# First-phase transposes of the normalised activations moved from TensorE plus a ScalarE copy to DMA transposes on the sync queue, with the tile loads rescheduled around them

A Trainium2 kernel in raw Bass, reviewed for correctness before it was run.

## The reference

~~~python
import numpy as np
import jax
import jax.numpy as jnp
def _softmax(x, axis=-1):
    return jax.nn.softmax(x, axis=axis)
def _gelu(x):
    return jax.nn.gelu(x, approximate=True)
def _silu(x):
    return jax.nn.silu(x)
def _sigmoid(x):
    return jax.nn.sigmoid(x)
def _layernorm(x, axis=-1, eps=1e-05):
    m = jnp.mean(x, axis=axis, keepdims=True)
    v = jnp.var(x, axis=axis, keepdims=True)
    return (x - m) / jnp.sqrt(v + eps)
def _scatter_add(tgt, idx, src, axis=0):
    return tgt.at[idx].add(src)
def _segment_sum(src, seg, n):
    return jax.ops.segment_sum(src, seg, n)
kernel_name = 'mk_sandwich_d1_jaxref_r2_9a5a61'
def setup_inputs(seed: int=0):
    np.random.seed(seed)
    _w = jnp.asarray
    def _L0_attn_setup():
        import jax, jax.numpy as jnp
        import numpy as np
        HEADS = 16
        key = jax.random.key(seed)
        k1, k2, k3 = jax.random.split(key, 3)
        B, N, C = (4, 2048, 512)
        x = jax.random.normal(k1, (B, N, C), dtype=jnp.float32)
        w_qkv = jax.random.normal(k2, (3 * C, C), dtype=jnp.float32) * C ** (-0.5)
        w_proj = jax.random.normal(k3, (C, C), dtype=jnp.float32) * C ** (-0.5)
        b_proj = jnp.zeros((C,), dtype=jnp.float32)
        return {'x': x, 'w_qkv': w_qkv, 'w_proj': w_proj, 'b_proj': b_proj}
    _L0_attn_in = _L0_attn_setup()
    def _L0_ffn_setup():
        import jax, jax.numpy as jnp
        import numpy as np
        from jax import lax
        H, DK, DV, N_EXP, CHUNK = (8, 64, 64, 4, 64)
        LORA, GATE_LR = (64, 16)
        NORMALIZER = 16.0
        EPS = 1e-05
        def chunk_gla(q, k, v, gk, C=CHUNK):
            L, h, dk = q.shape
            dv = v.shape[-1]
            nc = L // C
            qc, kc, vc, gc = (t.reshape(nc, C, h, -1) for t in (q, k, v, gk))
            g = jnp.cumsum(gc, axis=1)
            g_last = g[:, -1]
            qg = qc * jnp.exp(g)
            kg = kc * jnp.exp(-g)
            A = jnp.einsum('cthd,cshd->chts', qg, kg)
            A = A * jnp.tril(jnp.ones((C, C), q.dtype))
            o_intra = jnp.einsum('chts,cshe->cthe', A, vc)
            k_out = kc * jnp.exp(g_last[:, None] - g)
            chunk_kv = jnp.einsum('cthd,cthe->chde', k_out, vc)
            decay = jnp.exp(g_last)
            def step(S, inp):
                kv, dec, qg_c = inp
                o_inter = jnp.einsum('thd,hde->the', qg_c, S)
                return (S * dec[..., None] + kv, o_inter)
            S0 = jnp.zeros((h, dk, dv), q.dtype)
            _, o_inter = lax.scan(step, S0, (chunk_kv, decay, qg))
            return (o_intra + o_inter).reshape(L, h, dv)
        key = jax.random.key(seed)
        ks = jax.random.split(key, 20)
        B, L, Dh = (1, 2048, 512)
        KD, VD = (H * DK, H * DV)
        w = lambda i, shape: jax.random.normal(ks[i], shape, jnp.float32) * 0.02
        return {'x': jax.random.normal(ks[0], (B, L, Dh), jnp.float32), 'Wq': w(1, (Dh, KD)), 'Wk': w(2, (Dh, KD)), 'Wv': w(3, (Dh, VD)), 'Wqa': w(4, (Dh, LORA)), 'Wqb': w(5, (LORA, KD)), 'Wka': w(6, (Dh, LORA)), 'Wkb': w(7, (LORA, KD)), 'Wg1a': w(8, (Dh, GATE_LR)), 'Wg1b': w(9, (GATE_LR, KD)), 'bg1': jnp.zeros((KD,), jnp.float32), 'Wg2a': w(10, (Dh, GATE_LR)), 'Wg2b': w(11, (GATE_LR, KD)), 'bg2': jnp.zeros((KD,), jnp.float32), 'We': w(12, (Dh, N_EXP)), 'Wga': w(13, (Dh, LORA)), 'Wgb': w(14, (LORA, VD)), 'norm_w': jnp.ones((DV,), jnp.float32), 'Wo': w(15, (VD, Dh))}
    _L0_ffn_in = _L0_ffn_setup()
    _d = {'L0_attn_x': _L0_attn_in['x'], 'L0_attn_w_qkv': _L0_attn_in['w_qkv'], 'L0_attn_w_proj': _L0_attn_in['w_proj'], 'L0_attn_b_proj': _L0_attn_in['b_proj'], 'L0_ffn_Wq': _L0_ffn_in['Wq'], 'L0_ffn_Wk': _L0_ffn_in['Wk'], 'L0_ffn_Wv': _L0_ffn_in['Wv'], 'L0_ffn_Wqa': _L0_ffn_in['Wqa'], 'L0_ffn_Wqb': _L0_ffn_in['Wqb'], 'L0_ffn_Wka': _L0_ffn_in['Wka'], 'L0_ffn_Wkb': _L0_ffn_in['Wkb'], 'L0_ffn_Wg1a': _L0_ffn_in['Wg1a'], 'L0_ffn_Wg1b': _L0_ffn_in['Wg1b'], 'L0_ffn_bg1': _L0_ffn_in['bg1'], 'L0_ffn_Wg2a': _L0_ffn_in['Wg2a'], 'L0_ffn_Wg2b': _L0_ffn_in['Wg2b'], 'L0_ffn_bg2': _L0_ffn_in['bg2'], 'L0_ffn_We': _L0_ffn_in['We'], 'L0_ffn_Wga': _L0_ffn_in['Wga'], 'L0_ffn_Wgb': _L0_ffn_in['Wgb'], 'L0_ffn_norm_w': _L0_ffn_in['norm_w'], 'L0_ffn_Wo': _L0_ffn_in['Wo']}
    _x0 = _d['L0_attn_x']
    _d['L0_attn_x'] = jax.random.normal(jax.random.fold_in(jax.random.key(seed), 1), (2, 4096, 512), dtype=_x0.dtype)
    del _x0
    return _d
def reference(L0_attn_x, L0_attn_w_qkv, L0_attn_w_proj, L0_attn_b_proj, L0_ffn_Wq, L0_ffn_Wk, L0_ffn_Wv, L0_ffn_Wqa, L0_ffn_Wqb, L0_ffn_Wka, L0_ffn_Wkb, L0_ffn_Wg1a, L0_ffn_Wg1b, L0_ffn_bg1, L0_ffn_Wg2a, L0_ffn_Wg2b, L0_ffn_bg2, L0_ffn_We, L0_ffn_Wga, L0_ffn_Wgb, L0_ffn_norm_w, L0_ffn_Wo):
    def _L0_attn_ref(x, w_qkv, w_proj, b_proj):
        import jax, jax.numpy as jnp
        import numpy as np
        HEADS = 16
        B, N, C = x.shape
        H = HEADS
        D = C // H
        qkv = x @ w_qkv.T
        q, k, v = jnp.split(qkv, 3, axis=-1)
        def to_bhdn(t):
            return t.reshape(B, N, H, D).transpose(0, 2, 3, 1)
        q = jax.nn.relu(to_bhdn(q))
        k = jax.nn.relu(to_bhdn(k))
        v = to_bhdn(v)
        eps = jnp.finfo(q.dtype).eps
        ksum = k.sum(axis=-1)
        z = 1.0 / (jnp.einsum('bhd,bhdn->bhn', ksum, q) + eps)
        context = jnp.einsum('bhdn,bhen->bhde', v, k)
        out = jnp.einsum('bhde,bhen->bhdn', context, q)
        out = out * z[:, :, None, :]
        out = out.transpose(0, 3, 1, 2).reshape(B, N, C)
        return out @ w_proj.T + b_proj
    def _L0_ffn_ref(x, Wq, Wk, Wv, Wqa, Wqb, Wka, Wkb, Wg1a, Wg1b, bg1, Wg2a, Wg2b, bg2, We, Wga, Wgb, norm_w, Wo):
        import jax, jax.numpy as jnp
        import numpy as np
        from jax import lax
        H, DK, DV, N_EXP, CHUNK = (8, 64, 64, 4, 64)
        LORA, GATE_LR = (64, 16)
        NORMALIZER = 16.0
        EPS = 1e-05
        def chunk_gla(q, k, v, gk, C=CHUNK):
            L, h, dk = q.shape
            dv = v.shape[-1]
            nc = L // C
            qc, kc, vc, gc = (t.reshape(nc, C, h, -1) for t in (q, k, v, gk))
            g = jnp.cumsum(gc, axis=1)
            g_last = g[:, -1]
            qg = qc * jnp.exp(g)
            kg = kc * jnp.exp(-g)
            A = jnp.einsum('cthd,cshd->chts', qg, kg)
            A = A * jnp.tril(jnp.ones((C, C), q.dtype))
            o_intra = jnp.einsum('chts,cshe->cthe', A, vc)
            k_out = kc * jnp.exp(g_last[:, None] - g)
            chunk_kv = jnp.einsum('cthd,cthe->chde', k_out, vc)
            decay = jnp.exp(g_last)
            def step(S, inp):
                kv, dec, qg_c = inp
                o_inter = jnp.einsum('thd,hde->the', qg_c, S)
                return (S * dec[..., None] + kv, o_inter)
            S0 = jnp.zeros((h, dk, dv), q.dtype)
            _, o_inter = lax.scan(step, S0, (chunk_kv, decay, qg))
            return (o_intra + o_inter).reshape(L, h, dv)
        B, L, Dh = x.shape
        scale = DK ** (-0.5)
        q1 = (x @ Wq).reshape(B, L, H, DK) * scale
        k1 = (x @ Wk).reshape(B, L, H, DK)
        v = (x @ Wv).reshape(B, L, H, DV)
        q2 = (x @ Wqa @ Wqb).reshape(B, L, H, DK) * scale
        k2 = jax.nn.softmax((x @ Wka @ Wkb).reshape(B, L, H, DK), axis=-1)
        gk1 = (jax.nn.log_sigmoid(x @ Wg1a @ Wg1b + bg1) / NORMALIZER).reshape(B, L, H, DK)
        gk2 = (jax.nn.log_sigmoid(x @ Wg2a @ Wg2b + bg2) / NORMALIZER).reshape(B, L, H, DK)
        e = jax.nn.softmax(x @ We, axis=-1)
        _, idx = lax.top_k(e, 1)
        mask = jax.nn.one_hot(idx, N_EXP, dtype=x.dtype).sum(-2)
        rw = e * mask
        fac = jnp.swapaxes(rw, 1, 2)[:, :, :, None, None]
        mfac = jnp.swapaxes(mask, 1, 2)[:, :, :, None, None]
        q_e = q2[:, None] * fac
        k_e = k2[:, None] * fac
        gk_e = gk2[:, None] * mfac
        gla_b = jax.vmap(chunk_gla)
        o_dense = gla_b(q1, k1, v, gk1)
        gla_be = jax.vmap(jax.vmap(chunk_gla, in_axes=(0, 0, None, 0)))
        o_sparse = gla_be(q_e, k_e, v, gk_e).sum(axis=1)
        o = o_dense + o_sparse
        g = (x @ Wga @ Wgb).reshape(B, L, H, DV)
        o = o * lax.rsqrt(jnp.mean(o * o, axis=-1, keepdims=True) + EPS) * norm_w
        o = o * (g * jax.nn.sigmoid(g))
        return o.reshape(B, L, H * DV) @ Wo
    x = L0_attn_x
    x = x + _layernorm(_L0_attn_ref(_layernorm(x, axis=-1), L0_attn_w_qkv, L0_attn_w_proj, L0_attn_b_proj), axis=-1)
    x = x + _layernorm(_L0_ffn_ref(_layernorm(x, axis=-1), L0_ffn_Wq, L0_ffn_Wk, L0_ffn_Wv, L0_ffn_Wqa, L0_ffn_Wqb, L0_ffn_Wka, L0_ffn_Wkb, L0_ffn_Wg1a, L0_ffn_Wg1b, L0_ffn_bg1, L0_ffn_Wg2a, L0_ffn_Wg2b, L0_ffn_bg2, L0_ffn_We, L0_ffn_Wga, L0_ffn_Wgb, L0_ffn_norm_w, L0_ffn_Wo), axis=-1)
    return x
_drawn_inputs = setup_inputs
def setup_inputs(seed=0):
    import zlib
    import numpy as np
    out = dict(_drawn_inputs(seed))
    spreads = {'L0_attn_b_proj': (0.0, 0.1),
     'L0_ffn_bg1': (0.0, 0.1),
     'L0_ffn_bg2': (0.0, 0.8),
     'L0_ffn_norm_w': (1.0, 0.2)}
    factors = {'L0_ffn_Wqa': 8.0,
     'L0_ffn_Wqb': 8.0,
     'L0_ffn_Wka': 8.0,
     'L0_ffn_Wkb': 8.0,
     'L0_ffn_Wg2a': 8.0,
     'L0_ffn_Wg2b': 8.0,
     'L0_ffn_We': 8.0,
     'L0_ffn_Wg1a': 3.699,
     'L0_ffn_Wg1b': 3.988}
    for name, (base, spread) in spreads.items():
        noise = np.random.default_rng([zlib.crc32(name.encode()), seed]).standard_normal(out[name].shape)
        drawn = base * np.exp(spread * noise) if base else spread * noise
        out[name] = jnp.asarray(drawn.astype(out[name].dtype))
    for name, factor in factors.items():
        out[name] = (out[name] * factor).astype(out[name].dtype)
    return out
~~~

## The kernel before

This version passed the check below.

Parts that the change does not touch are left out, as marked.

~~~python
import concourse.bass as bass
from concourse import mybir
from contextlib import ExitStack
BATCH, SEQ, C = 2, 4096, 512
P = 128
KT = C // P
TILES = SEQ // P
GT = 4
GROUPS = TILES // GT
ALL = BATCH * TILES
ALL_GROUPS = BATCH * GROUPS
H1, D1 = 16, 32
H2, D2 = 8, 64
PAIRS = H2 // 2
NEXP = 4
REGION = 13060
PATHS = 1 + NEXP
LORA, GLR = 64, 16
ROW_G, ROW_ONE = LORA, LORA + 2 * GLR
HALF = P // 2
NORMALIZER = 16.0
EPS = 1e-5
EPS_Z = 1.1920928955078125e-07
MIX_BANKS = ((4, 5, 6, 7), (1, 2, 3, 4))
W_SCALE = 64.0
QZ_SCALE = 64.0
TINY = 1e-30
LS_SCALE = 16.0
S_SCALE = 8.0
LOW_SCALE = 1.0 / (W_SCALE * S_SCALE)
REGION2 = 13056
ACT_SET_LN_EXP = 6
CONSTS = {}
# ... lines 34 to 39 left out
N_CONSTS = _at
L_COLS = 2 * P + NEXP
def sandwich_kernel(nc, x_d, wqkv_d, wproj_d, bproj_d, wb_d, wl_d, ws_d, wo_d, nw_d, consts_d, out_d):
    f32, f16 = mybir.dt.float32, mybir.dt.float16
    ALU = mybir.AluOpType
    ACT = mybir.ActivationFunctionType
    X = mybir.AxisListType.X
    q_d = nc.dram_tensor("q_cols", [BATCH * TILES, P, KT * P], f32, kind="Internal").ap()
# ... lines 48 to 52 left out
    with ExitStack() as ctx:
        def sb(name, *shape, dt=f32):
            return ctx.enter_context(nc.sbuf_tensor(name, [P, *shape], dt))
# ... lines 56 to 64 left out
        eps_scaled = sb("eps_scaled", 1)
        ident16 = sb("ident16", P, dt=f16)
        def const(name):
            a, b = CONSTS[name]
# ... lines 69 to 78 left out
        def cut(*shape, own=0, dt=f32):
# ... lines 80 to 90 left out
            return a.rearrange(f"p ({' '.join(names)}) -> p {' '.join(names)}", **dict(zip(names, shape)))
        xn8 = cut(2 * GT, 2 * C, dt=f16)
        xT4 = cut(2, 2, KT, GT * P, dt=f16)
        q4 = cut(GT, KT, P)
        xf = cut(C)
# ... lines 96 to 119 left out
        xr = cut(2, C, own=1)
        loaded_at = max(cursor[1], KT * 3 * C + KT * L_COLS + 5 * C)
        cursor[1] = loaded_at
        xb, qb, ob = cut(2, C, own=1), cut(2, KT, P, own=1), cut(2, C, own=1)
# ... lines 124 to 147 left out
        eps_z, eps_y = sb("eps_z", 1), sb("eps_y", 1)
        ss = sb("ss", 3, 1)
        xmean, wsum = sb("xmean", 2, 1), sb("wsum", KT)
        lnv = sb("lnv", 3, 1)
        rstd = sb("rstd", 3, 1)
        lnv1, rstd1 = sb("lnv1", 1), sb("rstd1", 1)
        st1, mv1 = sb("st1", 6), sb("mv1", 2)
        ones = sb("ones", 1)
        lmax, ldiff, lexp, lsum, rr, rq = sb("lmax", 1), sb("ldiff", 4), sb("lexp", 4), sb("lsum", 1), sb("rr", 1), sb("rq", 1)
        lscore, lab, m4, hm = sb("lscore", 4), sb("lab", 1), sb("m4", 2, 4), sb("hm", NEXP, 2, dt=f16)
        kmax, ksum, krec, kfac = sb("kmax", H2), sb("ksum", H2), sb("krec", H2), sb("kfac", H2)
        oms, oln, ors = sb("oms", H2), sb("oln", H2), sb("ors", H2)
        psum = ctx.enter_context(nc.psum_tensor("psum", [P, 8, 512], f32))
        bank = [psum[:, i, :] for i in range(8)]
        bank16 = [x.bitcast(f16) for x in bank]
        sems = {}
        def S(name):
            if name not in sems:
                sems[name] = ctx.enter_context(nc.semaphore(name))
            return sems[name]
        CREDITS = {
            "scalar": ["xT4_full", "kh_ok", "q_read", "xh_ok",
                       "xnT_ok", "low1_ok", "labi_ok", "lexp_ok", "abs_ok", "ex_ok", "ln_ok", "sig_ok",
                       "v_ok", "ke_ok", "e1_ok", "e2_ok", "exs_ok", "q1T_ok", "k1T_ok", "q2T_ok", "k2T_ok",
                       "osq_ok", "ogT_ok", "z_ok", "xc_ok", "xnh_ok", "x1m_ok"],
            "vector": ["xn8_ok", "xf_ok", "kl_ok", "low_ok", "x1_ok", "xn_ok", "am1_ok", "am2_ok", "carry1_ok", "carry_ok", "ldiff_ok",
                       "same_ok", "osum_ok", "ls_ok", "lsl_ok", "sil_ok", "kd_ok", "k1g_ok", "q1g_ok", "q2g_ok",
                       "qz_ok", "on_ok", "og_ok", "out_ok", "hm_ok"],
            "tensor": ["xT4_pe", "q_pe", "k_pe", "moment_pe", "y_pe", "tr_pe", "a_pe", "t_pe", "u_pe", "low_pe",
                       "ix_pe", "inter_pe", "rx_pe", "route_pe", "g_pe", "o_pe", "k2_pe", "q1_pe", "q2_pe", "cum1_pe", "cum_pe", "sum_pe",
                       "den_pe", "og_pe", "wo_pe", "v_pe"],
            "gpsimd": ["kacc_ok", "am_ok", "vm_ok", "kr_ok", "k2g_ok", "state_ok"],
        }
        for names in CREDITS.values():
            for name in names:
                S(name)
        def cur(n):
            return n + 2
        def prev(n):
            return n + 1
        def loads(n, p):
            return (n - p) * 8 + 16
        def wait_alone(eng, sem, value):
            eng.wait_ge(sem, value)
            eng.nop(nofuse=True)
        def whole(ap):
            return ap.rearrange("p a b -> p (a b)")
        block = ctx.enter_context(nc.Block())
        @block.sync
        def _(sp):
            def load_tile(u, slot):
                sp.dma_start(x4[:, slot, :], x_t[bass.ds(u, 1), :, :].rearrange("a p c -> (a p) c")).then_inc(S(f"x4{slot}_in"), 16)
            def load(j, p):
                sp.dma_start(xb[:, p, :], x_p[bass.ds(j, 1), p, :, :].rearrange("a p c -> (a p) c")).then_inc(S(f"xb{p}_in"), 16)
                sp.dma_start(qb[:, p, :, :].rearrange("p a b -> p (a b)"),
                             q_p[bass.ds(j, 1), p, :, :].rearrange("a p c -> (a p) c")).then_inc(S(f"qb{p}_in"), 16)
            def store(j, p):
                wait_alone(sp, S("out_ok"), cur(j * 2 + p))
                sp.dma_start(out_p[bass.ds(j, 1), p, :, :].rearrange("a p c -> (a p) c"), ob[:, p, :]).then_inc(S(f"out{p}"), 16)
            sp.dma_start(cst[:, :], consts_d).then_inc(S("consts_in"), 16)
            for k in range(KT):
                sp.dma_start(w_in[:, k, :], wqkv_d[:, k, 0:2 * C]).then_inc(S(f"wqk{k}_in"), 16)
            for name in ("q4_out", "out0", "out1"):
                sp.sem_inc(S(name), 1)
            for t in range(GT):
                load_tile(t, t)
            wait_alone(sp, S("xf_ok"), cur(0))
            load_tile(GT, 0)
            with sp.Fori(0, ALL_GROUPS - 2) as g:
                for t in range(1, GT + 1):
                    wait_alone(sp, S("xf_ok"), cur(g * GT + t))
                    load_tile(g * GT + t + GT, t % GT)
            for t in range(1, GT):
                wait_alone(sp, S("xf_ok"), cur((ALL_GROUPS - 2) * GT + t))
                load_tile((ALL_GROUPS - 1) * GT + t, t)
            wait_alone(sp, S("q4_out"), 16 * GT * ALL_GROUPS + 1)
            for p in range(2):
                load(0, p)
            for p in range(2):
                wait_alone(sp, S("x1_ok"), 2 + p)
                wait_alone(sp, S("qz_ok"), 2 + p)
                load(1, p)
            with sp.Fori(2, ALL // 2) as j:
                for p in range(2):
                    wait_alone(sp, S("x1_ok"), j * 2 + p)
                    wait_alone(sp, S("qz_ok"), j * 2 + p)
                    load(j, p)
                    store(j - 2, p)
            for p in range(2):
                store(ALL // 2 - 2, p)
            for p in range(2):
                wait_alone(sp, S(f"out{p}"), BATCH * (TILES // 2 * 16) + 1)
        @block.tensor
        def _(pe):
            mm = nc.tensor.matmul
            for name in CREDITS["tensor"]:
                pe.sem_inc(S(name), 1)
            pe.wait_ge(S("setup"), 1)
# ... lines 246 to 249 left out
            def den(n, p, b, ahead=True, back=True):
                pe.wait_ge(S(f"qb{p}_in"), loads(n, p))
                if back:
                    pe.wait_ge(S("sel_ok"), (n - 2) * 4 + 4)
# ... lines 254 to 258 left out
            def y_mm(n, b):
                pe.wait_ge(S("qz_ok"), cur(n))
                mm(bank[0], ones16[:, :], bias16[:, :], start=True, stop=False)
                for g in range(KT):
                    last = mm3(bank[0], lambda x: qz16[:, x, g, :], lambda x: mix[b][:, x, g, :], False, g == KT - 1)
                last.then_inc(S("y_pe"), 1)
            def xn_transpose(n, again):
                pe.wait_ge(S("xn_ok"), cur(n))
# ... lines 267 to 269 left out
                for g in range(KT):
                    for part in range(2):
                        at = (part * KT + g) * P
                        last = nc.tensor.transpose(bank16[7][:, at:at + P], xn[:, part, g * P:(g + 1) * P], ident16[:, :])
                last.then_inc(S("t_pe"), 1)
            def low_rank(n):
                pe.wait_ge(S("xnT_ok"), cur(n))
                for part in range(2):
                    for g in range(KT):
                        last = mm3(bank[7][:, part * P:(part + 1) * P], lambda x: wl[:, x, g, part * P:(part + 1) * P],
                            lambda x: xnT[:, x, g, :], g == 0, g == KT - 1)
                last.then_inc(S("low_pe"), 1)
            def route(n):
                pe.wait_ge(S("am1_ok"), prev(n))
# ... lines 284 to 349 left out
            def transposes(n):
                pe.wait_ge(S("sil_ok"), cur(n))
                for src, where, ready in ((q1g, 5, "q1g_ok"), (k1g, 2, "k1g_ok"), (q2g, 4, "q2g_ok"), (k2g, 6, "k2g_ok")):
                    pe.wait_ge(S(ready), cur(n))
                    for g in range(PAIRS):
                        last = nc.tensor.transpose(bank[where][:, g * P:(g + 1) * P], src[:, g * P:(g + 1) * P], ident)
                    last.then_inc(S("tr_pe"), 1)
            def scores(n, path):
                kT, qT, where, k_ready, q_ready = ((k1T, q1T, (2, 5), "k1T_ok", "q1T_ok"), (k2T, q2T, (4, 6), "k2T_ok", "q2T_ok"))[path]
                pe.wait_ge(S(q_ready), cur(n))
                pe.wait_ge(S(k_ready), cur(n))
                for pr in range(PAIRS):
                    for odd in range(2):
                        h = slice(odd * D2, odd * D2 + D2)
                        last = mm(bank[where[odd]][:, pr * P:(pr + 1) * P], kT[h, pr, :], qT[h, pr, :], start=True, stop=True)
                last.then_inc(S("a_pe"), 1)
            def state_products(n, p, ahead):
                pe.wait_ge(S("vm_ok"), cur(n))
# ... lines 368 to 376 left out
                for pr in range(PAIRS):
                    for odd in range(2):
                        h = 2 * pr + odd
                        last = mm(psum[odd * D2:odd * D2 + D2, 3 * (pr // 2), (pr % 2) * 256:(pr % 2) * 256 + 256],
                                  k2g[:, h * D2:(h + 1) * D2], vm[:, :, h * D2:(h + 1) * D2], start=True, stop=True)
                last.then_inc(S("u_pe"), 1)
            by_row = bank[7].rearrange("p (f o r d) -> p f o r d", f=2, o=2, r=2)
            def inter(n, front):
# ... lines 385 to 390 left out
                for half in (1, 0):
                    if half == 0 and front:
                        pe.wait_ge(S("v_ok"), cur(n + 1))
                    for r in range(2):
# ... lines 395 to 415 left out
            def og_transpose(n, back):
# ... lines 417 to 419 left out
                for g in range(KT):
                    for part in range(2):
                        at = (part * KT + g) * P
                        last = nc.tensor.transpose(bank16[7][:, at:at + P], og16[:, part, g * P:(g + 1) * P], ident16[:, :])
                last.then_inc(S("og_pe"), 1)
            def out_mm(n):
# ... lines 426 to 445 left out
                if front:
                    project_q1(n)
                if tail:
                    og_transpose(t, back)
                if front:
                    project_q2(n)
                    cumulate(n, back)
                if tail:
                    out_mm(t)
                if front:
                    half_sums(n)
                if ahead:
                    y_mm(n + 1, b)
                if front:
                    transposes(n)
                    state_products(n, p, ahead)
                    scores(n, 0)
                if ahead:
                    xn_transpose(n + 1, back)
                if front:
                    scores(n, 1)
            def transpose4(g, p, t):
                u = g * GT + t
                pe.wait_ge(S("xn8_ok"), cur(u))
                pe.wait_ge(S("xT4_full"), g * GT + max(t, 1))
                for k in range(KT):
                    for part in range(2):
                        at = (part * KT + k) * P
                        last = nc.tensor.transpose(bank16[t % 2][:, at:at + P],
                                                   xn8[:, p * GT + t, part * C + k * P:part * C + (k + 1) * P], ident16[:, :])
                last.then_inc(S("xT4_pe"), 1)
            def keys(g, p, t):
                u = g * GT + t
                pe.wait_ge(S("xT4_full"), cur(u))
                pe.wait_ge(S("kl_ok"), prev(u))
                for k in range(KT):
                    last = mm3(bank[2], lambda x: xT4[:, p, x, k, t * P:(t + 1) * P], lambda x: wqk[:, x, k, C:2 * C],
                               k == 0, k == KT - 1)
                last.then_inc(S("k_pe"), 1)
            def queries(g, p, m):
                if m == 0:
                    pe.wait_ge(S("xT4_full"), g * GT + GT + 1)
                pe.wait_ge(S("q_read"), g * KT + m + 1)
                for k in range(KT):
                    last = mm3(bank[3], lambda x: wqk[:, x, k, m * P:(m + 1) * P], lambda x: xT4[:, p, x, k, :],
                               k == 0, k == KT - 1)
                last.then_inc(S("q_pe"), 1)
            def moments(g, p, t, first, final):
                pe.wait_ge(S("kl_ok"), cur(g * GT + t))
                if first and g > 0:
                    pe.wait_ge(S("moment_ok"), 2)
                for j in range(KT):
                    for x, y_, begins, ends in ((0, 0, True, False), (0, 1, False, False), (1, 0, False, True)):
                        last = mm(bank[4 + j], xn8[:, p * GT + t, x * C + j * P:x * C + (j + 1) * P], k16[:, y_, :],
                                  start=first and begins, stop=final and ends, skip_group_check=True)
                last.then_inc(S("moment_pe"), 1)
            def group(g, p, first=False, final=False, ahead=True):
                for t in range(GT):
                    keys(g, p, t)
                    if ahead:
                        transpose4(g + 1, 1 - p, t)
                    queries(g, p, t)
                    moments(g, p, t, first and t == 0, final and t == GT - 1)
            def key_sums(b):
                if b == 0:
                    pe.wait_ge(S("kacc_ok"), cur(ALL - 1))
                for g in range(KT):
                    for x in range(2):
                        last = mm(bank[0][:, b * KT + g:b * KT + g + 1], kacc[b][:, x, g * P:(g + 1) * P], ones[:, :],
                                  start=(x == 0), stop=(x == 1))
                last.then_inc(S("ksum_pe"), 1)
            def context(b):
                pe.wait_ge(S("moment_ok"), b * 2 + 2)
                pe.wait_ge(S("wv_in"), 16)
                for g in range(KT):
                    for j in range(KT):
                        last = mm(bank[1 + b][:, g * P:(g + 1) * P], wv[:, j, g * P:(g + 1) * P], moment[b][:, j, g * P:(g + 1) * P],
                                  start=(j == 0), stop=(j == KT - 1))
                last.then_inc(S("ctx_pe"), 1)
            def mixing(b):
                pe.wait_ge(S("ctx_ok"), (6, 8)[b])
                pe.wait_ge(S("wproj_ok"), 1)
                if b == 0:
                    pe.wait_ge(S("moment_ok"), 2 * BATCH)
                else:
                    pe.wait_ge(S("mix_f_ok"), KT)
                for g in range(KT):
                    mm(bank[MIX_BANKS[b][g]], ctxT[b][:, g, :], wproj[:, g, :], start=True, stop=True).then_inc(S("mix_pe"), 1)
            for t in range(GT):
                transpose4(0, 0, t)
            group(0, 0, first=True)
            with pe.Fori(1, GROUPS - 1, 2) as g:
                group(g, 1)
                group(g + 1, 0)
            group(GROUPS - 1, 1, final=True)
            group(GROUPS, 0, first=True)
            with pe.Fori(GROUPS + 1, ALL_GROUPS - 1, 2) as g:
                group(g, 1)
                group(g + 1, 0)
            group(ALL_GROUPS - 1, 1, final=True, ahead=False)
            key_sums(0)
            key_sums(1)
            context(0)
            mixing(0)
            den(0, 0, 0, ahead=False, back=False)
            context(1)
            pe.wait_ge(S("mix_ok"), 2)
            y_mm(0, 0)
            mixing(1)
            xn_transpose(0, again=False)
            pe.wait_ge(S("mix_f_ok"), 2 * KT)
            step(0, 0, 0, back=False, tail=False)
            step(1, 1, 0, tail=False)
            with pe.Fori(2, TILES - 2, 2) as n:
                step(n, 0, 0)
                step(n + 1, 1, 0)
            step(TILES - 2, 0, 0)
            pe.wait_ge(S("mix1_ok"), 2)
            step(TILES - 1, 1, 1)
            with pe.Fori(TILES, ALL - 2, 2) as n:
                step(n, 0, 1)
                step(n + 1, 1, 1)
# ... lines 568 to 572 left out
        def _(act):
# ... lines 574 to 578 left out
            for k in range(KT):
                act.wait_ge(S(f"wqk{k}_in"), 16)
                ac(wqk[:, 0, k, :], w_in[:, k, :], ACT.Copy, scale=W_SCALE).then_inc(S("wqk_high"), 1)
            act.wait_ge(S("setup"), 1)
            def rstd_of(n, k, src, eps):
# ... lines 584 to 588 left out
            def to_cols(n, dst, where, k, done):
                act.wait_ge(S("tr_pe"), n * 4 + 2 + k)
                ac(dst.rearrange("p a b -> p (a b)"), bank[where], ACT.Copy).then_inc(S(done), 1)
            def ahead_centre(n, p):
                act.wait_ge(S(f"xb{p}_in"), loads(n, p))
                ac(junk[:, :], xb[:, p, :], ACT.Copy, scale=1.0 / C, accum_out=xmean[:, p, :]).then_inc(S("xmean_ok"), 1)
                act.wait_ge(S("xmean_ok"), n + 1)
                ac(xb[:, p, :], xb[:, p, :], ACT.Identity, bias=xmean[:, p, :], scale=-1.0).then_inc(S("xc_ok"), 1)
            def ahead_norm1(n):
                act.wait_ge(S("y_pe"), cur(n))
                rstd_of(n, 0, bank[0], eps_y)
            def ahead_norm2(n, p):
                act.wait_ge(S("x1_ok"), cur(n))
                rstd_of(n, 1, x1[:, p, :], zero_eps)
                act.wait_ge(S("rstd1"), n + 1)
                act.wait_ge(S("t_pe"), prev(n))
                ac(xn[:, 0], x1[:, p, :], ACT.Copy, scale=rstd[:, 1, :]).then_inc(S("xnh_ok"), 1)
            def ahead_full(n, p):
                act.wait_ge(S("t_pe"), cur(n))
                act.wait_ge(S("q1_pe"), prev(n))
                ac(xnT.rearrange("p x a b -> p (x a b)"), bank16[7], ACT.Copy).then_inc(S("xnT_ok"), 1)
            def front_residual(n, p, again):
                if again:
# ... lines 612 to 618 left out
            def front_low(n):
                act.wait_ge(S("low_pe"), cur(n))
                act.wait_ge(S("q2_pe"), prev(n))
                up, down = slice(0, LORA), slice(LORA, P)
                parts = bank[7][:, 0:2 * P].rearrange("p (x c) -> p x c", x=2)
                ac(low[up, 0:4:2, :], parts[up], ACT.Copy, scale=LOW_SCALE)
                ac(low[down, 1, :], parts[down, 0, :], ACT.Identity, bias=one_rows[down, :], scale=LOW_SCALE)
                ac(low[down, 3, :], parts[down, 1, :], ACT.Copy, scale=LOW_SCALE).then_inc(S("low1_ok"), 1)
            def front_label(n):
                act.wait_ge(S("lab_ok"), n + 1)
                act.wait_ge(S("rx_pe"), prev(n))
                ac(lab_i[:, :], ident16[:, :], ACT.Copy, scale=lab[:, :]).then_inc(S("labi_ok"), 1)
            def front_router(n):
                act.wait_ge(S("ldiff_ok"), cur(n))
                ac(lexp[:, :], ldiff[:, :], ACT.Exp, scale=1.0 / W_SCALE, accum_out=lsum[:, :]).then_inc(S("lexp_ok"), 1)
            def front_gates(n, part):
                if part == 1:
                    act.wait_ge(S("abs_ok"), cur(n))
                    ac(gch, gch, ACT.Exp, scale=-1.0).then_inc(S("ex_ok"), 1)
# ... lines 638 to 643 left out
            def front_sig_high(n):
                act.wait_ge(S("ls_ok"), cur(n))
                ac(ls16[:, 0].rearrange("p a b -> p (a b)"), logsig[:, 0:2, :].rearrange("p a b -> p (a b)"), ACT.Copy,
                   scale=LS_SCALE).then_inc(S("lsh_ok"), 1)
            def front_sig(n):
                ac(logsig[:, 2, :], logsig[:, 2, :], ACT.Exp).then_inc(S("sig_ok"), 1)
            def front_v(n, p):
                act.wait_ge(S("v_pe"), cur(n))
                ac(v[:, p, :], bank[1], ACT.Copy, scale=1.0 / W_SCALE).then_inc(S("v_ok"), 1)
            def front_ke(n):
                act.wait_ge(S("kd_ok"), cur(n))
                ac(kd, kd, ACT.Exp).then_inc(S("ke_ok"), 1)
            def front_exps(n):
                act.wait_ge(S("cum1_pe"), cur(n))
                act.wait_ge(S("tr_pe"), n * 4 + 1)
                act.wait_ge(S("u_pe"), prev(n))
                ac(ep1, bank[1], ACT.Exp, scale=1.0 / LS_SCALE)
                ac(em1, bank[1], ACT.Exp, scale=-1.0 / LS_SCALE).then_inc(S("e1_ok"), 1)
# ... lines 662 to 669 left out
            def front_transposed(n):
                act.wait_ge(S("inter_pe"), prev(n))
                act.wait_ge(S("a_pe"), n * 2 + 1)
                to_cols(n, q1T, 5, 0, "q1T_ok")
                to_cols(n, k1T, 2, 1, "k1T_ok")
# ... lines 675 to 686 left out
            def back_og(n):
                act.wait_ge(S("og_pe"), cur(n))
                act.wait_ge(S("wo_pe"), prev(n))
                ac(ogT[:, :, :, :].rearrange("p x a b -> p (x a b)"), bank16[7], ACT.Copy).then_inc(S("ogT_ok"), 1)
            def back_norm3(n):
                act.wait_ge(S("wo_pe"), cur(n))
# ... lines 693 to 717 left out
                    back_norm3(t)
                if front:
                    front_exs(n, p)
                if ahead:
                    ahead_centre(n + 1, 1 - p)
                    ahead_norm1(n + 1)
                if front:
                    front_transposed(n)
                if ahead:
                    ahead_norm2(n + 1, 1 - p)
                if front:
                    front_transposed2(n)
                if ahead:
                    ahead_full(n + 1, 1 - p)
                if front:
                    front_residual(n, p, tail)
            def norm_tile(u):
                act.wait_ge(S("xmv_ok"), u + 1)
                ac(lnv1[:, :], mv1[:, 1:2], ACT.Ln, bias=zero_eps[:, :]).then_inc(S("xlnv_ok"), 1)
                act.wait_ge(S("xlnv_ok"), u + 1)
                ac(rstd1[:, :], lnv1[:, :], ACT.Exp, scale=-0.5).then_inc(S("xrstd_ok"), 1)
            def full4(g, p, t):
                act.wait_ge(S("xT4_pe"), cur(g * GT + t))
                ac(xT4[:, p, :, :, t * P:(t + 1) * P].rearrange("p x k c -> p (x k) c"),
                   bank16[t % 2].rearrange("p (k c) -> p k c", k=2 * KT), ACT.Copy).then_inc(S("xT4_full"), 1)
            def key_high(u):
                act.wait_ge(S("k_pe"), cur(u))
                act.wait_ge(S("moment_pe"), prev(u))
                act.wait_ge(S("kacc_ok"), prev(u))
                ac(k16[:, 0, :], bank[2], ACT.Relu).then_inc(S("kh_ok"), 1)
            def query(g, m):
                if m == 0:
                    act.wait_ge(S("q4_out"), g * (16 * GT) + 1)
                act.wait_ge(S("q_pe"), g * KT + m + 2)
                ac(q4[:, :, m, :], bank[3].rearrange("p (t c) -> p t c", t=GT), ACT.Relu,
                   scale=1.0 / W_SCALE).then_inc(S("q_read"), 1)
            def high(u, slot, moments_before=None):
                act.wait_ge(S("xf_ok"), cur(u))
                if moments_before is not None:
                    act.wait_ge(S("moment_pe"), prev(moments_before))
                ac(xn8[:, slot, 0:C], xf, ACT.Copy).then_inc(S("xh_ok"), 1)
            def store_q(g):
                wait_alone(act, S("q_read"), g * KT + KT + 1)
                for t in range(GT):
                    act.dma_start(q_g[bass.ds(g, 1), t, :, :].rearrange("a p c -> (a p) c"),
                                  q4[:, t, :, :].rearrange("p a b -> p (a b)")).then_inc(S("q4_out"), 16)
            def group(g, p, ahead=True, more=True):
                for t in range(GT):
                    next_p, next_t = (1 - p, t + 1) if t < GT - 1 else (p, 0)
                    go = more if t == GT - 1 else ahead
                    now = g * GT + t
                    if go:
                        norm_tile(now + GT + 1)
                    key_high(now)
                    if ahead:
                        full4(g + 1, 1 - p, t)
                    if go:
                        high(now + GT + 1, next_p * GT + next_t, now)
                    query(g, t)
                store_q(g)
            def keep_moments(b):
                act.wait_ge(S("moment_pe"), cur(b * TILES + TILES - 1))
                act.wait_ge(S("late_split"), 1)
                for j in range(2):
                    last = ac(moment[b][:, j, :], bank[4 + j], ACT.Copy)
                last.then_inc(S("moment_ok"), 1)
            def mixed(b):
                act.wait_ge(S("ctx_ok"), (6, 8)[b])
                for g in range(KT):
                    act.wait_ge(S("mix_pe"), b * KT + g + 1)
                    ac(mix_f[:, b, g, :], bank[MIX_BANKS[b][g]], ACT.Copy, scale=rk[:, b, g:g + 1]).then_inc(S("mix_f_ok"), 1)
            for t in range(GT + 1):
                norm_tile(t)
                high(t, t)
                if t < GT:
                    full4(0, 0, t)
            with act.Fori(0, GROUPS, 2) as g:
                group(g, 0)
                group(g + 1, 1)
            keep_moments(0)
            with act.Fori(GROUPS, ALL_GROUPS - 2, 2) as g:
                group(g, 0)
                group(g + 1, 1)
            group(ALL_GROUPS - 2, 0, more=False)
            group(ALL_GROUPS - 1, 1, ahead=False, more=False)
            keep_moments(1)
            mixed(0)
            ahead_z(0)
            ahead_centre(0, 0)
            ahead_norm1(0)
            mixed(1)
            ahead_norm2(0, 0)
            ahead_full(0, 0)
            step(0, 0, back=False, tail=False)
            step(1, 1, tail=False)
            with act.Fori(2, ALL - 2, 2) as n:
                step(n, 0)
                step(n + 1, 1)
# ... lines 816 to 824 left out
        def _(pool):
# ... lines 826 to 901 left out
            def front_vm(n, p):
                pool.wait_ge(S("v_ok"), cur(n))
                pool.wait_ge(S("hm_ok"), cur(n))
                wait_alone(pool, S("u_pe"), prev(n))
                for e in range(NEXP):
                    last = nc.gpsimd.tensor_scalar(vm[:, e, :], v[:, p, :], m4[:, p, e:e + 1], 1.0, ALU.mult, ALU.mult)
# ... lines 908 to 952 left out
            step(0, 0, back=False)
            with pool.Fori(1, ALL - 1, 2) as n:
                step(n, 1)
                step(n + 1, 0)
# ... lines 957 to 959 left out
        def _(dve):
# ... lines 961 to 968 left out
            dve.wait_ge(S("consts_in"), 16)
            ve.tensor_copy(ident16[:, :], ident)
            ve.memset(ones16[:, :], 1.0)
            ve.memset(ones[:, :], 1.0)
            ve.tensor_copy(centred16[:, :], centred)
            ve.tensor_copy(halves16[:, :], halves)
            for k in range(KT):
                dve.wait_ge(S(f"wqk{k}_in"), 16)
                dve.wait_ge(S("wqk_high"), k + 1)
                last = ve.scalar_tensor_tensor(wqk[:, 1, k, :], w_in[:, k, :], W_SCALE, wqk[:, 0, k, :], ALU.mult, ALU.subtract)
# ... lines 979 to 998 left out
            def back_masks(n):
                dve.wait_ge(S("a_pe"), n * 2 + 2)
                dve.wait_ge(S("o_pe"), prev(n))
                for odd in range(2):
# ... lines 1003 to 1005 left out
            def back_masks2(n):
                dve.wait_ge(S("a_pe"), n * 2 + 3)
                dve.wait_ge(S("am_ok"), prev(n))
                for odd in range(2):
# ... lines 1010 to 1012 left out
            def back_carry1(n, reset):
                dve.wait_ge(S("u_pe"), cur(n))
                dve.wait_ge(S("state_ok"), cur(n))
                if reset:
# ... lines 1017 to 1131 left out
            def ahead_qz_split(n):
                dve.wait_ge(S("qzf_ok"), n + 1)
                dve.wait_ge(S("y_pe"), prev(n))
                split(n, qz16.rearrange("p x a b -> p x (a b)"), qz[:, :], "qzh_ok", "qz_ok")
            def back_norm(n):
# ... lines 1137 to 1202 left out
            def tile_stats(g, t):
                u = g * GT + t
                dve.wait_ge(S(f"x4{t}_in"), g * 16 + 16)
                ve.bn_stats(st1[:, :], x4[:, t, :]).then_inc(S("xst_ok"), 1)
                wait_alone(dve, S("xst_ok"), u + 1)
                ve.bn_aggr(mv1[:, :], st1[:, :]).then_inc(S("xmv_ok"), 1)
            def tile_normed(g, p, t):
                u = g * GT + t
                dve.wait_ge(S("xrstd_ok"), u + 1)
                ve.tensor_scalar(xf, x4[:, t, :], mv1[:, 0:1], rstd1[:, :], ALU.subtract, ALU.mult).then_inc(S("xf_ok"), 1)
                dve.wait_ge(S("xf_ok"), cur(u))
                dve.wait_ge(S("xh_ok"), cur(u))
                ve.tensor_tensor(xn8[:, p * GT + t, C:2 * C], xf, xn8[:, p * GT + t, 0:C], ALU.subtract).then_inc(S("xn8_ok"), 1)
            def key_low(u):
                dve.wait_ge(S("kh_ok"), cur(u))
                ve.scalar_tensor_tensor(k16[:, 1, :], bank[2], 0.0, k16[:, 0, :], ALU.max, ALU.subtract).then_inc(S("kl_ok"), 1)
            def group(g, p, ahead=True, more=True):
                for t in range(GT):
                    now = g * GT + t
                    next_g, next_p, next_t = (g + 1, 1 - p, t + 1) if t < GT - 1 else (g + 2, p, 0)
                    go = more if t == GT - 1 else ahead
                    if go:
                        tile_stats(next_g, next_t)
# ... lines 1226 to 1228 left out
            def keep_moments(b):
                dve.wait_ge(S("moment_pe"), cur(b * TILES + TILES - 1))
                dve.wait_ge(S("late_split"), 1)
                for j in range(2, KT):
                    last = ve.tensor_copy(moment[b][:, j, :], bank[4 + j])
                last.then_inc(S("moment_ok"), 1)
            def key_totals():
# ... lines 1236 to 1238 left out
                key_blocks(0)
                ve.tensor_scalar(flat(ksum_q[:, :, :]), flat(ksum_c[:, :, :]), TINY, QZ_SCALE, ALU.max, ALU.mult).then_inc(S("ctx_ok"), 1)
                ve.tensor_scalar(flat(rk[:, :, :]), flat(ksum_c[:, :, :]), TINY, None, ALU.max).then_inc(S("ctx_ok"), 1)
                dve.wait_ge(S("ctx_ok"), 4)
                ve.reciprocal(flat(rk[:, :, :]), flat(rk[:, :, :])).then_inc(S("ctx_ok"), 1)
# ... lines 1244 to 1254 left out
            tile_normed(1, 1, 0)
            with dve.Fori(0, GROUPS, 2) as g:
                group(g, 0)
                group(g + 1, 1)
            keep_moments(0)
            with dve.Fori(GROUPS, ALL_GROUPS - 2, 2) as g:
                group(g, 0)
                group(g + 1, 1)
            group(ALL_GROUPS - 2, 0, more=False)
            group(ALL_GROUPS - 1, 1, ahead=False, more=False)
            keep_moments(1)
            key_totals()
# ... lines 1267 to 1283 left out
            step(1, 1, 0, tail=False)
            with dve.Fori(2, TILES - 2, 2) as n:
                step(n, 0, 0)
                step(n + 1, 1, 0)
# ... lines 1288 to 1290 left out
            step(TILES + 1, 1, 1)
            with dve.Fori(TILES + 2, ALL - 2, 2) as n:
                step(n, 0, 1)
                step(n + 1, 1, 1)
# ... lines 1295 to 1298 left out
def layouts(i):
    import numpy as np
    def tiles(w):
        return np.ascontiguousarray(w.reshape(w.shape[0] // P, P, w.shape[1]).transpose(1, 0, 2))
# ... lines 1303 to 1333 left out
    return {
# ... lines 1335 to 1342 left out
        "nw": np.ascontiguousarray(np.tile(a["L0_ffn_norm_w"], 2)[:, None]),
        "consts": cst,
    }
def kernel(**inputs):
# ... lines 1347 to 1351 left out
    args = [nc.dram_tensor(f"{n}_in", a.shape, mybir.dt.from_np(a.dtype), kind="ExternalInput").ap() for n, a in arrays.items()]
    out = nc.dram_tensor("out_rows", (BATCH * SEQ, C), mybir.dt.float32, kind="ExternalOutput").ap()
# ... lines 1354 to 1357 left out
~~~

## The change

The first phase needs each normalised tile in `xn8` (high and low fp16 halves) transposed into `xT4` for the key and query matmuls. The change drops the PE transposes into banks 0 and 1 and the ScalarE copy out of them. SP now issues one `dma_start_transpose` per tile, between the loads of the next group. TensorE and ScalarE lose that work, and `xT4`, double-buffered by group parity, is filled ahead of the matmuls.

~~~diff
--- before.py
+++ after.py
@@ -165,16 +165,16 @@
             if name not in sems:
                 sems[name] = ctx.enter_context(nc.semaphore(name))
             return sems[name]
         CREDITS = {
-            "scalar": ["xT4_full", "kh_ok", "q_read", "xh_ok",
+            "scalar": ["kh_ok", "q_read", "xh_ok",
                        "xnT_ok", "low1_ok", "labi_ok", "lexp_ok", "abs_ok", "ex_ok", "ln_ok", "sig_ok",
                        "v_ok", "ke_ok", "e1_ok", "e2_ok", "exs_ok", "q1T_ok", "k1T_ok", "q2T_ok", "k2T_ok",
                        "osq_ok", "ogT_ok", "z_ok", "xc_ok", "xnh_ok", "x1m_ok"],
             "vector": ["xn8_ok", "xf_ok", "kl_ok", "low_ok", "x1_ok", "xn_ok", "am1_ok", "am2_ok", "carry1_ok", "carry_ok", "ldiff_ok",
                        "same_ok", "osum_ok", "ls_ok", "lsl_ok", "sil_ok", "kd_ok", "k1g_ok", "q1g_ok", "q2g_ok",
                        "qz_ok", "on_ok", "og_ok", "out_ok", "hm_ok"],
-            "tensor": ["xT4_pe", "q_pe", "k_pe", "moment_pe", "y_pe", "tr_pe", "a_pe", "t_pe", "u_pe", "low_pe",
+            "tensor": ["q_pe", "k_pe", "moment_pe", "y_pe", "tr_pe", "a_pe", "t_pe", "u_pe", "low_pe",
                        "ix_pe", "inter_pe", "rx_pe", "route_pe", "g_pe", "o_pe", "k2_pe", "q1_pe", "q2_pe", "cum1_pe", "cum_pe", "sum_pe",
                        "den_pe", "og_pe", "wo_pe", "v_pe"],
             "gpsimd": ["kacc_ok", "am_ok", "vm_ok", "kr_ok", "k2g_ok", "state_ok"],
         }
@@ -208,19 +208,29 @@
             for k in range(KT):
                 sp.dma_start(w_in[:, k, :], wqkv_d[:, k, 0:2 * C]).then_inc(S(f"wqk{k}_in"), 16)
             for name in ("q4_out", "out0", "out1"):
                 sp.sem_inc(S(name), 1)
+            def turn_tile(g, p, t):
+                wait_alone(sp, S("xn8_ok"), cur(g * GT + t))
+                sp.dma_start_transpose(xT4[:, p, :, :, t * P:(t + 1) * P].rearrange("p x k c -> p (x k) c"),
+                                       xn8[:, p * GT + t, :]).then_inc(S(f"xT{t}_in"), 16)
+            def turn_group(g, p, busy=True, more=True):
+                for t in range(GT):
+                    wait_alone(sp, S("xf_ok"), cur(g * GT + t))
+                    if more:
+                        load_tile((g + 1) * GT + t, t)
+                    if t == 0 and busy:
+                        wait_alone(sp, S("q_pe"), (g - 1) * KT + 1)
+                    turn_tile(g, p, t)
             for t in range(GT):
                 load_tile(t, t)
-            wait_alone(sp, S("xf_ok"), cur(0))
-            load_tile(GT, 0)
-            with sp.Fori(0, ALL_GROUPS - 2) as g:
-                for t in range(1, GT + 1):
-                    wait_alone(sp, S("xf_ok"), cur(g * GT + t))
-                    load_tile(g * GT + t + GT, t % GT)
-            for t in range(1, GT):
-                wait_alone(sp, S("xf_ok"), cur((ALL_GROUPS - 2) * GT + t))
-                load_tile((ALL_GROUPS - 1) * GT + t, t)
+            turn_group(0, 0, busy=False)
+            turn_group(1, 1, busy=False)
+            with sp.Fori(2, ALL_GROUPS - 2, 2) as g:
+                turn_group(g, 0)
+                turn_group(g + 1, 1)
+            turn_group(ALL_GROUPS - 2, 0)
+            turn_group(ALL_GROUPS - 1, 1, more=False)
             wait_alone(sp, S("q4_out"), 16 * GT * ALL_GROUPS + 1)
             for p in range(2):
                 load(0, p)
             for p in range(2):
@@ -463,29 +473,20 @@
                 if ahead:
                     xn_transpose(n + 1, back)
                 if front:
                     scores(n, 1)
-            def transpose4(g, p, t):
-                u = g * GT + t
-                pe.wait_ge(S("xn8_ok"), cur(u))
-                pe.wait_ge(S("xT4_full"), g * GT + max(t, 1))
-                for k in range(KT):
-                    for part in range(2):
-                        at = (part * KT + k) * P
-                        last = nc.tensor.transpose(bank16[t % 2][:, at:at + P],
-                                                   xn8[:, p * GT + t, part * C + k * P:part * C + (k + 1) * P], ident16[:, :])
-                last.then_inc(S("xT4_pe"), 1)
             def keys(g, p, t):
                 u = g * GT + t
-                pe.wait_ge(S("xT4_full"), cur(u))
+                pe.wait_ge(S(f"xT{t}_in"), g * 16 + 16)
                 pe.wait_ge(S("kl_ok"), prev(u))
                 for k in range(KT):
                     last = mm3(bank[2], lambda x: xT4[:, p, x, k, t * P:(t + 1) * P], lambda x: wqk[:, x, k, C:2 * C],
                                k == 0, k == KT - 1)
                 last.then_inc(S("k_pe"), 1)
             def queries(g, p, m):
                 if m == 0:
-                    pe.wait_ge(S("xT4_full"), g * GT + GT + 1)
+                    for t in range(1, GT):
+                        pe.wait_ge(S(f"xT{t}_in"), g * 16 + 16)
                 pe.wait_ge(S("q_read"), g * KT + m + 1)
                 for k in range(KT):
                     last = mm3(bank[3], lambda x: wqk[:, x, k, m * P:(m + 1) * P], lambda x: xT4[:, p, x, k, :],
                                k == 0, k == KT - 1)
@@ -498,13 +499,11 @@
                     for x, y_, begins, ends in ((0, 0, True, False), (0, 1, False, False), (1, 0, False, True)):
                         last = mm(bank[4 + j], xn8[:, p * GT + t, x * C + j * P:x * C + (j + 1) * P], k16[:, y_, :],
                                   start=first and begins, stop=final and ends, skip_group_check=True)
                 last.then_inc(S("moment_pe"), 1)
-            def group(g, p, first=False, final=False, ahead=True):
+            def group(g, p, first=False, final=False):
                 for t in range(GT):
                     keys(g, p, t)
-                    if ahead:
-                        transpose4(g + 1, 1 - p, t)
                     queries(g, p, t)
                     moments(g, p, t, first and t == 0, final and t == GT - 1)
             def key_sums(b):
                 if b == 0:
@@ -530,10 +529,8 @@
                 else:
                     pe.wait_ge(S("mix_f_ok"), KT)
                 for g in range(KT):
                     mm(bank[MIX_BANKS[b][g]], ctxT[b][:, g, :], wproj[:, g, :], start=True, stop=True).then_inc(S("mix_pe"), 1)
-            for t in range(GT):
-                transpose4(0, 0, t)
             group(0, 0, first=True)
             with pe.Fori(1, GROUPS - 1, 2) as g:
                 group(g, 1)
                 group(g + 1, 0)
@@ -541,9 +538,9 @@
             group(GROUPS, 0, first=True)
             with pe.Fori(GROUPS + 1, ALL_GROUPS - 1, 2) as g:
                 group(g, 1)
                 group(g + 1, 0)
-            group(ALL_GROUPS - 1, 1, final=True, ahead=False)
+            group(ALL_GROUPS - 1, 1, final=True)
             key_sums(0)
             key_sums(1)
             context(0)
             mixing(0)
@@ -735,12 +732,8 @@
                 act.wait_ge(S("xmv_ok"), u + 1)
                 ac(lnv1[:, :], mv1[:, 1:2], ACT.Ln, bias=zero_eps[:, :]).then_inc(S("xlnv_ok"), 1)
                 act.wait_ge(S("xlnv_ok"), u + 1)
                 ac(rstd1[:, :], lnv1[:, :], ACT.Exp, scale=-0.5).then_inc(S("xrstd_ok"), 1)
-            def full4(g, p, t):
-                act.wait_ge(S("xT4_pe"), cur(g * GT + t))
-                ac(xT4[:, p, :, :, t * P:(t + 1) * P].rearrange("p x k c -> p (x k) c"),
-                   bank16[t % 2].rearrange("p (k c) -> p k c", k=2 * KT), ACT.Copy).then_inc(S("xT4_full"), 1)
             def key_high(u):
                 act.wait_ge(S("k_pe"), cur(u))
                 act.wait_ge(S("moment_pe"), prev(u))
                 act.wait_ge(S("kacc_ok"), prev(u))
@@ -768,10 +761,8 @@
                     now = g * GT + t
                     if go:
                         norm_tile(now + GT + 1)
                     key_high(now)
-                    if ahead:
-                        full4(g + 1, 1 - p, t)
                     if go:
                         high(now + GT + 1, next_p * GT + next_t, now)
                     query(g, t)
                 store_q(g)
@@ -788,10 +779,8 @@
                     ac(mix_f[:, b, g, :], bank[MIX_BANKS[b][g]], ACT.Copy, scale=rk[:, b, g:g + 1]).then_inc(S("mix_f_ok"), 1)
             for t in range(GT + 1):
                 norm_tile(t)
                 high(t, t)
-                if t < GT:
-                    full4(0, 0, t)
             with act.Fori(0, GROUPS, 2) as g:
                 group(g, 0)
                 group(g + 1, 1)
             keep_moments(0)
~~~

## The check

The check is the build for the chip, then a run in the instruction-level simulator with its race detector on. The run must end, and the outputs must be finite and agree with the reference within bounds. The ways it can end:

A. it passes
B. a data race: two accesses to the same memory (SBUF, PSUM or DRAM) that nothing orders, a PSUM bank conflict among them
C. a semaphore race: a wait that different increments can meet, or an increment or clear that is not ordered with a wait and can change what the wait sees
D. deadlock or hang: instructions wait on each other for ever, whether the build finds the cycle, the simulator stops, or the run times out
E. NaN or inf turns up in an output or on the way
F. wrong values: finite, but they differ from the reference by more than the check allows
G. a read of memory that was never written or still holds another tile's data, or an access out of bounds
H. the build refuses the kernel: no space, an operand or instruction that the hardware rules do not allow, or a check of the builder such as low-precision accumulation
I. the chip stops the program with an error

## The review, before the run

**Layout.** The source is `xn8[:, p * GT + t, :]`, [128, 1024] fp16. The destination is `xT4[:, p, :, :, t*P:(t+1)*P]` viewed as [128, 8, 128]. Strides 2048 (x) and 512 (k) merge legally. Block x*KT+k matches the old `(part * KT + k) * P` order. The dtype is 2 bytes, there are 128 partitions, and column offsets are multiples of 256 bytes. It remains unproven here that the builder accepts an SBUF source with a three-dimensional destination.

**Trip counts.** ALL_GROUPS is 16. SP covers groups 0 and 1, then 2 to 13 in the loop, then 14 and 15. Parity matches PE's `group` calls. Loads cover groups 1 to 15 once each. Safe.

**x4 reuse.** `load_tile((g + 1) * GT + t, t)` follows `xf_ok` at `cur(g * GT + t)`, the last reader of that slot. Safe.

**xT4 reuse.** Group g overwrites the half used by g-2. SP waits `q_pe >= (g - 1) * KT + 1`. With one credit, that is the value after `queries(g-2, 3)`; for g=2 it is 5. PE is in order, so the keys of g-2 are done too. Safe.

**xn8 reuse.** ScalarE's `high` waits `moment_pe` at `prev(now)`, so moments through now-1 are done. The overwritten slot belonged to tile now-3. Its moments follow its `keys`, which waited for its transpose. Safe if that wait really means its own transpose landed.

**Deadlock.** The load of (g+1, 0) is issued before the `q_pe` wait. Every tile that `queries(g, 0)` needs is normalised by the end of group g-1. No cycle is visible. `xT4_full` and `xT4_pe` have no remaining use in the shown code.

**PSUM.** Banks 0 and 1 lose users in this phase. Only SP issues transposes, so there is one crossbar stream.

**xT{t}_in, the least trusted place.** `turn_tile` ends in `.then_inc(S(f"xT{t}_in"), 16)`. The buffer has eight slots (p, t), but there are only four semaphores, indexed by t. PE waits `xT{t}_in >= g * 16 + 16`. That is sound only if transpose (g+1, t) cannot be issued until transpose (g, t) is known complete.

- t=0, start: `turn_group(0, 0, busy=False)` and `turn_group(1, 1, busy=False)` have no PE wait. Transpose (1,0) needs `xf_ok` and `xn8_ok` of tile 4. VectorE produces these in its prologue (`tile_normed(1, 1, 0)`) before any key matmul. Nothing on SP waits for `xT0_in`. Both DMAs may be outstanding when `keys(0, 0, 0)` waits for 16.
- t=0, steady state: transpose (g+1,0) needs `q_pe >= g * KT + 1`, which means `queries(g-1, 3)`. Tile (g+1,0) is normalised in VectorE's group g-1. Neither implies PE has passed the wait for transpose (g,0).
- t=1: tile (g+1,1) is normalised in VectorE's group g at t=0. If `key_low` precedes it there, as the hidden lines suggest, it follows `keys(g, 0)`. That proves only `xT0_in`. The wait on `xT1_in` sits later, in `queries(g, 0)`.
- t=2 and 3: these follow `keys(g, 1)`, hence `queries(g, 0)`, which waited on xT1 to xT3. Ordered.

The Trainium skill's page "DMA: Bandwidth & Descriptors" says a DMA's 16 increments come from engines that finish independently. It says completion is not FIFO per issuer, and that two outstanding DMAs on one semaphore can fill each other's count. So 16 on `xT0_in` can be a mixture from groups 0 and 1, and PE may read part of `xT4` before it lands.

The visible older DMA semaphores avoid this. `x4{slot}_in`, `xb{p}_in` and `qb{p}_in` are reissued only after their consumer has waited. `q4_out` is waited on only at whole-group totals.

In simulated time the earlier transpose probably finishes microseconds before the next one starts, so values should be right. An order-based detector should still object to the wait. If it treats one queue's DMAs as ordered completions, the version passes.

**Numerics.** The same fp16 bits are moved; nothing changes.

Chances: A 22%, B 7%, C 55%, D 2%, E 1%, F 2%, G 1%, H 9%, I 1%.

Forecast: C

## The result

The version failed with a semaphore race.

~~~text
SemaphoreRace: PE (I-403) waits for semaphore $194 xT0_in >= 16, which can be met by SP (I-69) (incremented it to 16) and also by SP (I-93) (incremented it to 32): on hardware the wait may pass after either.
~~~

## The repair

A later version passed the same check. Against the failing version:

~~~diff
--- before.py
+++ after.py
@@ -212,28 +212,28 @@
             def turn_tile(g, p, t):
                 wait_alone(sp, S("xn8_ok"), cur(g * GT + t))
                 sp.dma_start_transpose(xT4[:, p, :, :, t * P:(t + 1) * P].rearrange("p x k c -> p (x k) c"),
                                        xn8[:, p * GT + t, :]).then_inc(S(f"xT{t}_in"), 16)
             def turn_group(g, p, busy=True, more=True):
                 for t in range(GT):
                     wait_alone(sp, S("xf_ok"), cur(g * GT + t))
                     if more:
                         load_tile((g + 1) * GT + t, t)
-                    if t == 0 and busy:
-                        wait_alone(sp, S("q_pe"), (g - 1) * KT + 1)
+                    if busy:
+                        wait_alone(sp, S("k_pe"), cur((g - 1) * GT + t))
                     turn_tile(g, p, t)
             for t in range(GT):
                 load_tile(t, t)
             turn_group(0, 0, busy=False)
-            turn_group(1, 1, busy=False)
-            with sp.Fori(2, ALL_GROUPS - 2, 2) as g:
-                turn_group(g, 0)
-                turn_group(g + 1, 1)
+            with sp.Fori(1, ALL_GROUPS - 3, 2) as g:
+                turn_group(g, 1)
+                turn_group(g + 1, 0)
+            turn_group(ALL_GROUPS - 3, 1)
             turn_group(ALL_GROUPS - 2, 0)
             turn_group(ALL_GROUPS - 1, 1, more=False)
             wait_alone(sp, S("q4_out"), 16 * GT * ALL_GROUPS + 1)
             for p in range(2):
                 load(0, p)
             for p in range(2):
                 wait_alone(sp, S("x1_ok"), 2 + p)
                 wait_alone(sp, S("qz_ok"), 2 + p)
                 load(1, p)
~~~

## Which parts matter

Each of these was run through the same check:

- only the part of the repair at lines 221 to 222 (from `if t == 0 and busy:`) of the failing version: failed with a semaphore race, as before
- only the part of the repair at lines 227 to 230 (from `turn_group(1, 1, busy=False)`) of the failing version: failed with a semaphore race, as before

## Why

The fault is one completion semaphore per tile index shared by two transposes that can both be outstanding. `turn_tile` ends in `.then_inc(S(f"xT{t}_in"), 16)`, so tile t of every group counts on the same `xT{t}_in`. `keys` waits with `pe.wait_ge(S(f"xT{t}_in"), g * 16 + 16)`.

These semaphores are in neither `CREDITS` nor SP's `sem_inc` list, so they start at 0. The wait `xT0_in >= 16` can only be the one in `keys(0, 0, 0)`. The increment to 16 is transpose (0, 0), the first on `xT0_in`. The increment to 32 is the second, transpose (1, 0).

The failing SP stream runs `turn_group(0, 0, busy=False)` and then `turn_group(1, 1, busy=False)`. Transpose (1, 0) waits only for `xf_ok` and `xn8_ok` of tile 4. VectorE and ScalarE prepare that tile in their prologues, without waiting for any key matmul. Nothing on SP ahead of that transpose waits for `xT0_in` or for `keys(0, 0, 0)`. So transpose (1, 0) may increment `xT0_in` before PE has passed its wait for 16, and that is what the message states.

Later groups have the same gap. With `busy`, transpose (g+1, 0) waits for `q_pe >= g * KT + 1`. With the credit of 1, that value is reached after `queries(g-1, 3)`, which stands before `keys(g, 0)` on PE, with `moments(g-1, 3)` between them. That wait protects the `xT4` half but falls one step short of the semaphore.

Tile t=1 is also open. ScalarE runs `key_high(now)` before `high(now + GT + 1, ...)`, so tile (g+1, 1) follows `keys(g, 0)`. PE waits on `xT1_in` only after that, in `queries(g, 0)`. Tiles 2 and 3 follow `keys(g, 1)`, which comes after `queries(g, 0)` has waited on `xT1_in` to `xT3_in`, so they were already ordered after those waits; `keys(g, 2)` and `keys(g, 3)` test the same values a second time.

The repair has two parts, and both are needed.

- **The wait.** `wait_alone(sp, S("k_pe"), cur((g - 1) * GT + t))` runs for every t. `k_pe` starts at 1, so it reaches u + 2 = `cur(u)` when `keys` of tile u completes. Tile (g-1, t) has then passed its wait on `xT{t}_in`, and the next increment cannot be taken for it. The same wait also covers `xT4` reuse, since `keys(g-1, 0)` comes after `queries(g-2, 3)` in PE order, so dropping the `q_pe` wait loses nothing.
- **The start.** The loop now begins at group 1 with `busy` left true, so group 1 is guarded too.

With only the wait replaced, group 1 still ran with `busy=False`, and the check failed as before. With only the start changed, group 1 tested `q_pe >= (1 - 1) * KT + 1 = 1`, which the initial credit already meets. The wait was empty, and the check failed as before.

This is a cure. It adds a true order between PE's consumption and the next increment on the semaphore. The new loop bounds and the split-off `turn_group(ALL_GROUPS - 3, 1)` only keep groups 1 to 15 covered once each with the right parity. Leaving the old loop alone and writing `turn_group(1, 1)` together with the `k_pe` wait should be equivalent (not run). By the order above, the `k_pe` waits for t = 2 and 3 look redundant for the data (not run); whether the detector would accept the second tests in `keys(g, 2)` and `keys(g, 3)` without them is not shown. Eight semaphores, one per (p, t), would be another route if four more can be had (not run).

The evidence does not print the messages of the two partial runs. It also does not show whether the failing version's values would have been right.

## On a chip

It could do harm on a chip. The Trainium skill's page "DMA: Bandwidth & Descriptors" says up to 16 engines finish independently and that two DMAs in flight on one semaphore can fill each other's count, with stale reads observed on trn2, so `keys` could multiply part of `xT4` before it has landed. Whether these two transposes actually overlap in time is not shown; transpose (1, 0) comes several tiles later, so it may be rare.

## The review in hindsight

The review was right. The deciding step was the test it set for the counter: "That is sound only if transpose (g+1, t) cannot be issued until transpose (g, t) is known complete." It then applied that test to each t, at the start and in steady state. It found that the two `busy=False` calls let both `xT0_in` increments be outstanding at `keys(0, 0, 0)`, which is the pair the tool named. It also saw that the `q_pe` wait protects the data buffer and not the semaphore.

One weakness is small. For t=1 it leaned on "If `key_low` precedes it there, as the hidden lines suggest". The shown ScalarE code settles the order without hidden lines: `key_high(now)` comes before `high(now + GT + 1, ...)`, and `xn8_ok` waits for `xh_ok`. The same lines support its verdict that t=2 and t=3 were ordered.

Its doubt about the builder accepting the transpose is answered by the later version, which passed with the same `dma_start_transpose`.

## What to carry to other kernels

When a DMA replaces an engine's producer step, check its completion semaphore apart from its buffer: where the consumer waits for each DMA separately, check that the previous one is known complete (here, because the consumer has passed its wait for it) before the next DMA on that semaphore is issued. A double-buffered tile with one semaphore for both halves and a wait per transfer needs that check, even where the reuse of the data is already safe. Put numbers into the guard for the first trips, credits included: with only the start changed, group 1's guard `q_pe >= 1` was met by the credit alone, and with only the wait replaced, leaving group 1 unguarded was enough to fail the check.
